# A change to a kernel

A Trainium2 kernel in raw Bass. Each change is traced through the code before it is run; then its result is given, and at the end why.

## The inputs

From the reference program:

~~~python
kernel_name = 'mk_adj_preln_d4_adj_r2_e38b14'
~~~

The reference program's inputs, by name, type and shape:

~~~text
x: float32 [64, 128, 384]
adj: float32 [64, 128, 128]
L0_gnn_Wq: float32 [384, 384]
L0_gnn_Wk: float32 [384, 384]
L0_gnn_Wv: float32 [384, 384]
L0_gnn_bv: float32 [384]
L0_gnn_Wo: float32 [384, 384]
L0_gnn_bo: float32 [384]
L1_gnn_W_left: float32 [384, 384]
L1_gnn_b_left: float32 [384]
L1_gnn_W_self: float32 [384, 384]
L1_gnn_b_self: float32 [384]
L1_gnn_W_right: float32 [384, 384]
L1_gnn_b_right: float32 [384]
L1_gnn_gamma: float32 [384]
L1_gnn_beta: float32 [384]
L2_gnn_Wl: float32 [2, 384, 384]
L2_gnn_bl: float32 [2, 384]
L2_gnn_Ws: float32 [2, 384, 384]
L2_gnn_bs: float32 [2, 384]
L2_gnn_Wr: float32 [2, 384, 384]
L2_gnn_br: float32 [2, 384]
L2_gnn_ln_w: float32 [2, 384]
L2_gnn_ln_b: float32 [2, 384]
L3_gnn_Wq: float32 [384, 384]
L3_gnn_Wk: float32 [384, 384]
L3_gnn_Wv: float32 [384, 384]
L3_gnn_bv: float32 [384]
L3_gnn_Wo: float32 [384, 384]
L3_gnn_bo: float32 [384]
~~~

## The kernel

This version passes the check below. Parts that the changes do not touch are left out, as marked.

~~~python
from contextlib import ExitStack
import concourse.bass as bass
from concourse import mybir
F32 = mybir.dt.float32
F32R = mybir.dt.float32r
ALU = mybir.AluOpType
ACT = mybir.ActivationFunctionType
AX = mybir.AxisListType
GRAPHS, NODES, FEATURES, HEADS = 64, 128, 384, 12
HEAD = FEATURES // HEADS
CHUNKS = FEATURES // 128
PER_CHUNK = HEADS // CHUNKS
GROUP = 4
GROUPS = GRAPHS // GROUP
SCORES = HEADS
BANKS_PER_GROUP = GROUP * CHUNKS
SCALE = float(FEATURES) ** -0.5
EPS_IN, EPS_OUT, EPS_SUM = 1e-5, 1e-12, 1e-10
BIAS_TIMES = {"attention0": 2.0, "attention3": 1.0}
PASSES = ("attention0", "convolution1", "convolution2a", "convolution2b", "attention3")
WEIGHTS, VECTORS = 4, 5
def build(nc, x_in, adj_in, consts_in, weights_in, vectors_in, out):
    x1 = nc.dram_tensor("x_after_0", [GRAPHS, NODES, FEATURES], F32, kind="Internal").ap()
    x2 = nc.dram_tensor("x_after_1", [GRAPHS, NODES, FEATURES], F32, kind="Internal").ap()
    h2 = nc.dram_tensor("h_inside_2", [GRAPHS, NODES, FEATURES], F32, kind="Internal").ap()
    x3 = nc.dram_tensor("x_after_2", [GRAPHS, NODES, FEATURES], F32, kind="Internal").ap()
    source = (x_in, x1, x2, h2, x3)
    residual = (x_in, x1, None, x2, x3)
    target = (x1, x2, h2, x3, out)
    with ExitStack() as ctx:
        def sb(name, shape, dtype=F32):
            return ctx.enter_context(nc.sbuf_tensor(name, shape, dtype))
        def sem(name):
            return ctx.enter_context(nc.semaphore(name))
# ... lines 35 to 38 left out
        minus_half = sb("minus_half", [128, GROUP])
        weights = sb("weights", [128, WEIGHTS, CHUNKS, FEATURES])
        weights_high = sb("weights_high", [128, WEIGHTS, CHUNKS, FEATURES], F32R)
        weights_low = sb("weights_low", [128, WEIGHTS, CHUNKS, FEATURES], F32R)
        vectors = sb("vectors", [128, 2, VECTORS, FEATURES])
        xs = sb("xs", [128, GROUP, FEATURES])
# ... lines 45 to 47 left out
        hs = sb("hs", [128, GROUP, FEATURES])
        adj = sb("adj", [128, GROUP, NODES])
        stats = sb("stats", [128, GROUP, 6])
        moments = sb("moments", [128, GROUP, 2])
        var_eps = sb("var_eps", [128, GROUP])
        neg_mean = sb("neg_mean", [128, GROUP])
        rstd = sb("rstd", [128, GROUP])
# ... lines 55 to 59 left out
        kT = sb("kT", [128, CHUNKS, GROUP, PER_CHUNK, NODES])
        values = sb("values", [128, GROUP, HEADS, 128])
# ... lines 62 to 91 left out
        bank = [ctx.enter_context(nc.psum_tensor(f"bank{i}", [128, 512], F32)) for i in range(8)]
        proj_bank, score_bank, probsT_bank = bank[0:2], bank[2:4], bank[4:6]
# ... lines 94 to 107 stand in the diff
        v_made, v_kept = sem("v_made"), sem("v_kept")
        scores_made, scores_kept = sem("scores_made"), sem("scores_kept")
        max_found, abs_found, max_taken, exp_done = sem("max_found"), sem("abs_found"), sem("max_taken"), sem("exp_done")
        sums_found, sums_inverted, sums_guarded, probs_ready = sem("sums_found"), sem("sums_inverted"), sem("sums_guarded"), sem("probs_ready")
# ... lines 112 to 124 stand in the diff
        right_made, right_kept = sem("right_made"), sem("right_kept")
        own_made, own_copied, own_kept = sem("own_made"), sem("own_copied"), sem("own_kept")
        u_max_found, u_max_scaled, u_exp_done = sem("u_max_found"), sem("u_max_scaled"), sem("u_exp_done")
        e_adj_done, denom_done, denom_inverted = sem("e_adj_done"), sem("denom_done"), sem("denom_inverted")
        attn_done, diag_done, attnT_made, attnT_kept = (
            sem("attn_done"), sem("diag_done"), sem("attnT_made"), sem("attnT_kept"))
        mix_made, mix_kept = sem("mix_made"), sem("mix_kept")
        o_bn, o_mv, o_var, o_pow, o_rstd_done = (
            sem("o_bn"), sem("o_mv"), sem("o_var"), sem("o_pow"), sem("o_rstd_done"))
# ... lines 134 to 141 stand in the diff
            return vectors[:, p % 2, v, :]
# ... lines 143 to 145 left out
        def first_group(p):
            return GROUPS if PASSES[p] == "attention3" else 0 if p == 0 else GROUPS * (p - 1)
        def is_attention(p):
# ... lines 149 to 154 stand in the diff
            with eng.Fori(1, GROUPS - 1) as i:
                body(i + n0, i, False, False)
            body(n0 + GROUPS - 1, GROUPS - 1, False, True)
        block = ctx.enter_context(nc.Block())
        @block.sync
        def _(sp):
            def graphs(dram, i):
# ... lines 162 to 229 stand in the diff
                            store(i - 1, GROUP - 1, GROUP * n, True)
# ... lines 231 to 242 stand in the diff
                pe.matmul(to, left_high, right_high, start=c == 0, stop=False)
                pe.matmul(to, left_high, right_low, start=False, stop=False)
# ... lines 245 to 254 stand in the diff
                        pe.wait_ge(hT_kept, CHUNKS * n + 1)
                    for b in range(GROUP):
                        mm = pe.transpose(proj_bank[c % 2][:, b * 128:(b + 1) * 128],
                                          hs[:, b, c * 128:(c + 1) * 128], ident)
                    mm.then_inc(hT_made, 1)
                def project_chunk(n, w, m, to, made):
# ... lines 261 to 266 left out
                    mm.then_inc(made, 1)
# ... lines 268 to 334 left out
                def body(n, i, first, last):
                    scores(n, 0, 0)
                    scores(n, 0, 1)
                    if not first:
# ... lines 339 to 344 stand in the diff
                        transpose_probs(n - 1, 2, 2)
                    project_v(n, 1)
                    if not first:
# ... lines 348 to 375 left out
                    weigh_values(n, 1, 1)
# ... lines 377 to 382 stand in the diff
                        transpose_h(n + 1, 2, False)
# ... lines 384 to 398 left out
                        project_out(n, 3)
# ... lines 400 to 414 stand in the diff
                        mm = product(to[:, 0:FEATURES], gT_high[:, b % 2, c], gT_low[:, b % 2, c],
                                     weights_high[:, w, c], weights_low[:, w, c], c)
                    mm.then_inc(made, 1)
                def transpose_attn(n, b):
                    pe.wait_ge(attn_done, GROUP * n + b + 1)
                    pe.wait_ge(attnT_kept, GROUP * n + b)
# ... lines 421 to 427 stand in the diff
                    for c in range(CHUNKS):
                        mm = pe.transpose(gT_bank[:, c * 128:(c + 1) * 128], hs[:, b, c * 128:(c + 1) * 128], ident)
                    mm.then_inc(gT_made, 1)
# ... lines 431 to 437 left out
                def mix(n, b):
                    pe.wait_ge(mix_kept, GROUP * n + b)
                    pe.wait_ge(attnT_kept, GROUP * n + b + 1)
                    pe.wait_ge(left_kept, GROUP * n + b + 1)
                    pe.matmul(mix_bank[:, 0:FEATURES], attn_leftT[:], left[:], start=True, stop=False)
                    pe.wait_ge(right_kept, GROUP * n + b + 1)
                    pe.matmul(mix_bank[:, 0:FEATURES], attn_rightT[:], right[:], start=False, stop=True
                              ).then_inc(mix_made, 1)
                def body(n, i, first, last):
# ... lines 447 to 460 stand in the diff
                gram(n0, 0)
                groups_of(pe, p, body)
            pe.wait_ge(consts_loaded, 16)
            for p in range(len(PASSES)):
                (attention if is_attention(p) else convolution)(p)
# ... lines 466 to 480 stand in the diff
                    act.copy(flat(hT_high[:, c]), proj_bank[c % 2][:, :]).then_inc(hT_rounded, 1)
                def keep_q(n, m):
                    act.wait_ge(q_made, CHUNKS * n + m + 1)
                    act.mul(flat(qT[:, m]), proj_bank[(m + 1) % 2][:, :], SCALE).then_inc(q_kept, 1)
                def keep_k(n, m):
                    act.wait_ge(k_made, CHUNKS * n + m + 1)
                    for g in (0, 1):
                        ins = act.copy(kT[g * HEAD:(g + 1) * HEAD, m, :, g],
                                       proj_bank[m % 2][g * HEAD:(g + 1) * HEAD, :].rearrange("p (b n) -> p b n", b=GROUP))
                    ins.then_inc(k_kept_act, 1)
# ... lines 491 to 493 left out
                def keep_probsT(n, b, m):
                    t = CHUNKS * b + m
                    act.wait_ge(probsT_made, BANKS_PER_GROUP * n + t + 1)
                    act.copy(flat(probsT[:, m]), probsT_bank[t % 2][:, :]).then_inc(probsT_kept, 1)
                def round_headsT(n, b):
# ... lines 499 to 505 stand in the diff
                def keep_all_probsT(n, b):
# ... lines 507 to 512 stand in the diff
                    if not first:
                        round_headsT(n - 1, 2)
                    if not first:
# ... lines 516 to 518 left out
                    if not first:
                        keep_probsT(n - 1, 3, 2)
                    if not first:
# ... lines 522 to 536 stand in the diff
                            round_hT(n + 1, c)
# ... lines 538 to 546 left out
                    else:
# ... lines 548 to 551 left out
                        round_headsT(n, 2)
# ... lines 553 to 564 stand in the diff
            def convolution(p):
                def keep_gT(n, b):
                    act.wait_ge(gT_made, GROUP * n + b + 1)
                    act.copy(flat(gT[:, b % 2]), gT_bank[:, 0:FEATURES]).then_inc(gT_kept, 1)
                    act.copy(flat(gT_high[:, b % 2]), gT_bank[:, 0:FEATURES]).then_inc(gT_rounded, 1)
                def copy_own(n, b):
                    act.wait_ge(own_made, GROUP * n + b + 1)
                    act.wait_ge(mix_kept, GROUP * n + b)
                    act.copy(own[:], own_bank[:, 0:FEATURES]).then_inc(own_copied, 1)
                def exponentials(n, b):
# ... lines 575 to 577 left out
                    act.activation(e[:], u_bank[:, 0:128], ACT.Exp, bias=neg_max_scaled[:], scale=SCALE,
                                   accum_out=e_sum[:]).then_inc(u_exp_done, 1)
                def normalise_out(count, b):
                    act.wait_ge(o_rstd_done, count)
# ... lines 582 to 587 stand in the diff
                        if more:
                            keep_gT(n1, b1)
                        if b > 0 or not first:
                            normalise_out(GROUP * n + b, (b - 1) % GROUP)
# ... lines 592 to 628 stand in the diff
                        x_of = held_x[:, b - 2]
                    pool.tensor_tensor(res[:, b], x_of, vector(p, BO), ALU.add).then_inc(res_made, 1)
                def take_max(n, b):
                    pool.wait_ge(abs_found, GROUP * n + b + 1)
                    pool.tensor_tensor(probs[:, b], probs[:, b],
                                       row_max[:, b].unsqueeze(2).to_broadcast([128, HEADS, NODES]),
                                       ALU.subtract).then_inc(max_taken, 1)
                def normalise_probs(n, b):
                    pool.wait_ge(sums_guarded, GROUP * n + b + 1)
                    pool.tensor_tensor(probs[:, b], probs[:, b],
                                       inv_kept[:, b].unsqueeze(2).to_broadcast([128, HEADS, NODES]),
                                       ALU.mult).then_inc(probs_ready, 1)
                def body(n, i, first, last):
                    for b in (0, 1):
                        keep_residual(n, b, first)
                    if not first:
                        normalise_probs(n - 1, 3)
                    take_max(n, 0)
# ... lines 647 to 654 stand in the diff
                    take_max(n, 3)
# ... lines 656 to 666 stand in the diff
                def split_gT(n, b):
                    pool.wait_ge(gT_rounded, GROUP * n + b + 1)
                    pool.tensor_tensor(flat(gT_low[:, b % 2]), flat(gT[:, b % 2]), flat(gT_high[:, b % 2]).bitcast(F32),
                                       ALU.subtract).then_inc(gT_split, 1)
                def out_deviation(count, b):
                    pool.wait_ge(o_var, count)
                    pool.tensor_tensor(o_rstd[:, b % 2:b % 2 + 1], o_var_eps[:], minus_half[:, 0:1], ALU.pow
                                       ).then_inc(o_pow, 1)
                    pool.wait_ge(o_pow, count)
                    pool.tensor_tensor(o_shift[:, b % 2:b % 2 + 1], o_neg_mean[:], o_rstd[:, b % 2:b % 2 + 1],
                                       ALU.mult).then_inc(o_rstd_done, 1)
                def scale_and_shift(count):
                    pool.wait_ge(o_normed, count)
                    pool.tensor_tensor(normed[:], normed[:], vector(p, GAMMA), ALU.mult).then_inc(o_scaled, 1)
# ... lines 681 to 686 stand in the diff
                            out_deviation(GROUP * n + b, (b - 1) % GROUP)
                        if not (last and b == GROUP - 1):
                            split_gT(n1, b1)
# ... lines 690 to 707 stand in the diff
        @block.vector
        def _(dve):
# ... lines 710 to 733 stand in the diff
                def split_hT(n, c):
                    dve.wait_ge(hT_rounded, CHUNKS * n + c + 1)
                    dve.tensor_tensor(flat(hT_low[:, c]), proj_bank[c % 2][:, :], flat(hT_high[:, c]).bitcast(F32),
                                      ALU.subtract).then_inc(hT_kept, 1)
                def keep_k(n, m):
                    dve.wait_ge(k_made, CHUNKS * n + m + 1)
                    for g in (2, 3):
                        ins = dve.tensor_copy(kT[g * HEAD:(g + 1) * HEAD, m, :, g],
                                              proj_bank[m % 2][g * HEAD:(g + 1) * HEAD, :]
                                              .rearrange("p (b n) -> p b n", b=GROUP))
                    ins.then_inc(k_kept_dve, 1)
                def split_headsT(n, b):
                    dve.wait_ge(headsT_rounded, GROUP * n + b + 1)
                    dve.tensor_tensor(flat(headsT_low[:, b % 2]), headsT_bank[:, 0:FEATURES],
                                      flat(headsT_high[:, b % 2]).bitcast(F32), ALU.subtract).then_inc(headsT_kept, 1)
# ... lines 749 to 764 left out
                def find_max(n, b):
                    dve.wait_ge(scores_kept, BANKS_PER_GROUP * n + CHUNKS * b + CHUNKS)
                    dve.tensor_reduce(row_max[:, b], probs[:, b], AX.X, ALU.max).then_inc(max_found, 1)
# ... lines 768 to 783 left out
                def body(n, i, first, last):
# ... lines 785 to 806 left out
                    invert_sums(n, 1)
# ... lines 808 to 815 stand in the diff
                    find_max(n, 2)
                    add_bias(n, 3, 2)
                    find_abs(n, 2)
# ... lines 819 to 829 stand in the diff
                        for m in range(CHUNKS):
                            keep_k(n + 1, m)
                    else:
# ... lines 833 to 837 left out
                        split_headsT(n, 2)
# ... lines 839 to 848 stand in the diff
            def convolution(p):
                BL, BR, BS, GAMMA, BETA = range(5)
                n0 = first_group(p)
                residuals = 0 if p == 1 else -GROUPS
                def keep_side(n, b, to, bank_, v, made, kept):
                    dve.wait_ge(made, GROUP * n + b + 1)
                    dve.tensor_tensor(to[:], bank_[:, 0:FEATURES], vector(p, v), ALU.add).then_inc(kept, 1)
# ... lines 856 to 859 left out
                def find_max(n, b):
                    dve.wait_ge(u_made, GROUP * n + b + 1)
                    dve.tensor_reduce(neg_max[:], u_bank[:, 0:128], AX.X, ALU.max, negate=True).then_inc(u_max_found, 1)
                def attention_rows(n, b):
                    dve.wait_ge(c_adj_loaded[b], 16 * n + 16)
                    dve.wait_ge(u_exp_done, GROUP * n + b + 1)
                    dve.tensor_tensor_reduce(out=e_adj[:], in0=e[:], in1=adj[:, b], scale=1.0, scalar=0.0,
                                             op0=ALU.mult, op1=ALU.add, accum_out=e_adj_sum[:]).then_inc(e_adj_done, 1)
# ... lines 868 to 878 left out
                def mix_own(n, b):
# ... lines 880 to 891 left out
                    dve.tensor_scalar(o_var_eps[:], o_moments[:, 1:2], EPS_OUT, None, ALU.add).then_inc(o_var, 1)
                def keep_y(n, b, count):
                    dve.wait_ge(c_y_stored[b], 16 * n)
                    if residual[p] is not None:
                        dve.wait_ge(c_res_loaded[b], 16 * (n + residuals) + 16)
                    dve.wait_ge(o_shifted, count)
                    if residual[p] is not None:
                        dve.scalar_tensor_tensor(out=ys[:, b], in0=normed[:], scalar=0.0, in1=res[:, b],
                                                 op0=ALU.max, op1=ALU.add).then_inc(c_y_kept, 1)
# ... lines 901 to 914 stand in the diff
                        if b > 0:
                            keep_y(n, b - 1, GROUP * n + b)
                        elif not first:
                            keep_y(n - 1, GROUP - 1, GROUP * n)
# ... lines 919 to 932 stand in the diff
def kernel(x, adj, L0_gnn_Wq, L0_gnn_Wk, L0_gnn_Wv, L0_gnn_bv, L0_gnn_Wo, L0_gnn_bo, L1_gnn_W_left, L1_gnn_b_left,
# ... lines 934 to 947 left out
    weights = (
# ... lines 949 to 967 left out
~~~

## The check

Each version is built for the chip and then run in the instruction-level simulator with its race detector on. The run must end, and the outputs must be finite and agree with the reference within bounds. A version can fail by a data race, a semaphore race, a deadlock, NaN or inf, wrong values, a read of memory that it has not written, or a refusal by the build. The simulator fills memory that was never written with NaN and refuses most reads of bytes that still belong to an earlier tile.

## Change 1, to the kernel above

~~~diff
--- before.py
+++ after.py
@@ -94,14 +94,16 @@
         headsT_bank, y_bank = bank[6], bank[7]
         left_bank, right_bank, own_bank, attnT_bank, gT_bank, u_bank, mix_bank = bank[0:7]
         consts_loaded = sem("consts_loaded")
-        consts_set = sem("consts_set")
-        params_loaded = [sem(f"params_loaded{p}") for p in range(len(PASSES))]
+        keys_zeroed, values_zeroed = sem("keys_zeroed"), sem("values_zeroed")
+        weight_loaded = [sem(f"weight_loaded{w}") for w in range(WEIGHTS)]
+        vectors_loaded = [sem(f"vectors_loaded{p}") for p in range(len(PASSES))]
         pass_done = sem("pass_done")
         weights_rounded, weights_split = sem("weights_rounded"), sem("weights_split")
-        a_x_loaded, a_adj_loaded, x_held = sem("a_x_loaded"), sem("a_adj_loaded"), sem("x_held")
+        x_loaded, h_made = sem("x_loaded"), sem("h_made")
+        bn_done, mv_done, var_done, pow_done, rstd_done = (
+            sem("bn_done"), sem("mv_done"), sem("var_done"), sem("pow_done"), sem("rstd_done"))
+        a_adj_loaded, x_held = sem("a_adj_loaded"), sem("x_held")
         a_y_stored = [sem(f"a_y_stored{half}") for half in range(2)]
-        a_bn, a_mv, a_var, a_rstd = sem("a_bn"), sem("a_mv"), sem("a_var"), sem("a_rstd")
-        a_pow, a_h = sem("a_pow"), sem("a_h")
         hT_made, hT_rounded, hT_kept = sem("hT_made"), sem("hT_rounded"), sem("hT_kept")
         q_made, q_kept = sem("q_made"), sem("q_kept")
         k_made, k_kept_act, k_kept_dve = sem("k_made"), sem("k_kept_act"), sem("k_kept_dve")
@@ -112,13 +114,10 @@
         probsT_made, probsT_kept = sem("probsT_made"), sem("probsT_kept")
         headsT_made, headsT_rounded, headsT_kept = sem("headsT_made"), sem("headsT_rounded"), sem("headsT_kept")
         y_made, a_y_kept, res_made = sem("y_made"), sem("a_y_kept"), sem("res_made")
-        c_x_loaded = sem("c_x_loaded")
         c_h_loaded = [sem(f"c_h_loaded{b}") for b in range(GROUP)]
         c_adj_loaded = [sem(f"c_adj_loaded{b}") for b in range(GROUP)]
         c_res_loaded = [sem(f"c_res_loaded{b}") for b in range(GROUP)]
         c_y_stored = [sem(f"c_y_stored{b}") for b in range(GROUP)]
-        c_bn, c_mv, c_var, c_rstd = sem("c_bn"), sem("c_mv"), sem("c_var"), sem("c_rstd")
-        c_pow, c_h = sem("c_pow"), sem("c_h")
         gT_made, gT_kept, gT_rounded = sem("gT_made"), sem("gT_kept"), sem("gT_rounded")
         gT_split, u_made = sem("gT_split"), sem("u_made")
         left_made, left_kept = sem("left_made"), sem("left_kept")
@@ -134,8 +133,10 @@
         o_normed, o_scaled, o_shifted, c_y_kept = (
             sem("o_normed"), sem("o_scaled"), sem("o_shifted"), sem("c_y_kept"))
         matrices = [len(ms) for ms in weights_in]
-        def params(p):
-            return 16 * (len(weights_in[p]) + len(vectors_in[p]))
+        def loads_of_weight(p, w):
+            return 16 * sum(1 for count in matrices[:p + 1] if w < count)
+        def splits_of_weight(p, w):
+            return sum(matrices[:p]) + w + 1
         def flat(ap):
             return ap.rearrange("p a b -> p (a b)")
         def vector(p, v):
@@ -149,6 +150,13 @@
             return PASSES[p].startswith("attention")
         def normalises(p):
             return PASSES[p] != "convolution2b"
+        def normalised(p, n):
+            return n - first_group(p) + GROUPS * sum(1 for q in range(p) if normalises(q))
+        def next_normalised(p, n, last):
+            if not last:
+                return normalised(p, n + 1) if normalises(p) else None
+            more = p + 1 < len(PASSES) and normalises(p + 1)
+            return normalised(p + 1, first_group(p + 1)) if more else None
         def groups_of(eng, p, body):
             n0 = first_group(p)
             body(n0, 0, True, False)
@@ -162,68 +170,88 @@
                 return dram[bass.ts(i, GROUP)].rearrange("b n d -> n b d")
             def graph(dram, i, b):
                 return dram[bass.ds(i * GROUP + b, 1)].rearrange("b n d -> (b n) d")
-            def load_params(p):
-                for w, m in enumerate(weights_in[p]):
-                    sp.dma_start(weights[:, w], m.rearrange("(c k) n -> k c n", k=128)
-                                 ).then_inc(params_loaded[p], 16)
+            def load_weight(p, w):
+                sp.dma_start(weights[:, w], weights_in[p][w].rearrange("(c k) n -> k c n", k=128)
+                             ).then_inc(weight_loaded[w], 16)
+            def load_vectors(p):
                 for v, vec in enumerate(vectors_in[p]):
-                    sp.dma_start(vector(p, v), vec.partition_broadcast(128)).then_inc(params_loaded[p], 16)
-            def attention(p):
-                n0 = first_group(p)
-                sp.dma_start(xs[:], graphs(source[p], 0)).then_inc(a_x_loaded, 16)
-                sp.dma_start(adj[:], graphs(adj_in, 0)).then_inc(a_adj_loaded, 16)
-                if p == 0:
-                    load_params(0)
+                    sp.dma_start(vector(p, v), vec.partition_broadcast(128)).then_inc(vectors_loaded[p], 16)
+            def load_next_params(p):
                 if p + 1 < len(PASSES):
                     sp.wait_ge(weights_split, sum(matrices[:p + 1]))
-                    load_params(p + 1)
+                    for w in range(matrices[p + 1]):
+                        load_weight(p + 1, w)
+                    load_vectors(p + 1)
+            def wait_stored(p, groups):
+                stored = a_y_stored if is_attention(p) else c_y_stored
+                for s in stored:
+                    sp.wait_ge(s, 16 * (first_group(p) + groups))
+            def load_x(p, i, last):
+                if last:
+                    wait_stored(p, 1)
+                    sp.dma_start(xs[:], graphs(source[p + 1], 0)).then_inc(x_loaded, 16)
+                else:
+                    sp.dma_start(xs[:], graphs(source[p], i + 1)).then_inc(x_loaded, 16)
+            def load_adj(i):
+                sp.dma_start(adj[:], graphs(adj_in, i)).then_inc(a_adj_loaded, 16)
+            def load_adj_of_graph(i, b):
+                sp.dma_start(adj[:, b], graph(adj_in, i, b)).then_inc(c_adj_loaded[b], 16)
+            def attention(p):
+                load_next_params(p)
+                if p > 0:
+                    wait_stored(p - 1, GROUPS)
                 pairs = target[p].rearrange("(i h b) n d -> h n i b d", h=2, b=2)
                 def store(n, i, half):
                     sp.wait_ge(a_y_kept, GROUP * n + 2 * half + 2)
                     sp.dma_start(pairs[half, :, i], ys[:, 2 * half:2 * half + 2]).then_inc(a_y_stored[half], 16)
                 def body(n, i, first, last):
+                    if next_normalised(p, n, last) is not None:
+                        sp.wait_ge(x_held, 2 * n + 2)
+                        load_x(p, i, last)
+                    if not first:
+                        store(n - 1, i - 1, 1)
+                    if not last or p + 1 < len(PASSES):
+                        sp.wait_ge(scores_kept, BANKS_PER_GROUP * n + BANKS_PER_GROUP)
                     if not last:
-                        sp.wait_ge(x_held, 2 * n + 2)
-                        sp.dma_start(xs[:], graphs(source[p], i + 1)).then_inc(a_x_loaded, 16)
-                    if not first:
-                        store(n - 1, i - 1, 1)
-                    if not last:
-                        sp.wait_ge(scores_kept, BANKS_PER_GROUP * n + BANKS_PER_GROUP)
-                        sp.dma_start(adj[:], graphs(adj_in, i + 1)).then_inc(a_adj_loaded, 16)
+                        load_adj(i + 1)
+                    elif p + 1 < len(PASSES):
+                        for b in range(GROUP):
+                            load_adj_of_graph(0, b)
                     store(n, i, 0)
                     if last:
                         store(n, i, 1)
                 groups_of(sp, p, body)
-                for half in range(2):
-                    sp.wait_ge(a_y_stored[half], 16 * (n0 + GROUPS))
             def convolution(p):
-                n0 = first_group(p)
-                if normalises(p):
-                    sp.dma_start(xs[:], graphs(source[p], 0)).then_inc(c_x_loaded, 16)
-                for b in range(GROUP):
-                    if not normalises(p):
-                        sp.dma_start(hs[:, b], graph(source[p], 0, b)).then_inc(c_h_loaded[b], 16)
-                    sp.dma_start(adj[:, b], graph(adj_in, 0, b)).then_inc(c_adj_loaded[b], 16)
-                    if residual[p] is not None:
+                if residual[p] is not None:
+                    for b in range(GROUP):
                         sp.dma_start(res[:, b], graph(residual[p], 0, b)).then_inc(c_res_loaded[b], 16)
-                sp.wait_ge(weights_split, sum(matrices[:p + 1]))
-                load_params(p + 1)
+                load_next_params(p)
+                wait_stored(p - 1, GROUPS)
                 def store(i, b, count, more):
                     sp.wait_ge(c_y_kept, count)
                     sp.dma_start(graph(target[p], i, b), ys[:, b]).then_inc(c_y_stored[b], 16)
                     if more and residual[p] is not None:
                         sp.dma_start(res[:, b], graph(residual[p], i + 1, b)).then_inc(c_res_loaded[b], 16)
                 def body(n, i, first, last):
-                    if not last and normalises(p):
-                        sp.wait_ge(c_h, GROUP * n + GROUP)
-                        sp.dma_start(xs[:], graphs(source[p], i + 1)).then_inc(c_x_loaded, 16)
+                    following = next_normalised(p, n, last)
+                    if following is not None:
+                        sp.wait_ge(h_made, GROUP * following)
+                        load_x(p, i, last)
                     for b in range(GROUP):
+                        sp.wait_ge(e_adj_done, GROUP * n + b + 1)
                         if not last:
-                            sp.wait_ge(e_adj_done, GROUP * n + b + 1)
-                            sp.dma_start(adj[:, b], graph(adj_in, i + 1, b)).then_inc(c_adj_loaded[b], 16)
+                            load_adj_of_graph(i + 1, b)
+                        elif not is_attention(p + 1):
+                            load_adj_of_graph(0, b)
+                        elif b == GROUP - 1:
+                            load_adj(0)
                         if not last and not normalises(p):
                             sp.wait_ge(gT_made, GROUP * n + b + 1)
                             sp.dma_start(hs[:, b], graph(source[p], i + 1, b)).then_inc(c_h_loaded[b], 16)
+                        if last and not normalises(p + 1):
+                            sp.wait_ge(gT_made, GROUP * n + b + 1)
+                            sp.wait_ge(c_y_stored[b], 16 * (first_group(p) + 1))
+                            sp.dma_start(hs[:, b], graph(source[p + 1], 0, b)).then_inc(c_h_loaded[b], 16)
                         if b > 0:
                             store(i, b - 1, GROUP * n + b, not last)
                         elif not first:
@@ -231,12 +259,17 @@
                     if last:
                         store(i, GROUP - 1, GROUP * n + GROUP, False)
                 groups_of(sp, p, body)
-                for b in range(GROUP):
-                    sp.wait_ge(c_y_stored[b], 16 * (n0 + GROUPS))
+            sp.dma_start(xs[:], graphs(x_in, 0)).then_inc(x_loaded, 16)
             sp.dma_start(consts[:], consts_in).then_inc(consts_loaded, 16)
+            for w in range(matrices[0]):
+                load_weight(0, w)
+                if w == 1:
+                    load_adj(0)
+            load_vectors(0)
             for p in range(len(PASSES)):
                 (attention if is_attention(p) else convolution)(p)
                 finish_pass(sp, p)
+            wait_stored(len(PASSES) - 1, GROUPS)
         @block.tensor
         def _(pe):
             def product(to, left_high, left_low, right_high, right_low, c):
@@ -245,10 +278,9 @@
                 return pe.matmul(to, left_low, right_high, start=False, stop=c == CHUNKS - 1)
             def attention(p):
                 WQ, WK, WV, WO = range(4)
-                pe.wait_ge(weights_split, sum(matrices[:p + 1]))
                 def transpose_h(n, c, first):
                     if c == 0:
-                        pe.wait_ge(a_h, GROUP * n + GROUP)
+                        pe.wait_ge(h_made, GROUP * normalised(p, n) + GROUP)
                     if c < 2 and not first:
                         pe.wait_ge(v_kept, GROUP * n - GROUP + 3 + c)
                     if c == 2:
@@ -339,6 +371,8 @@
                         transpose_probs(n - 1, 2, 0)
                         transpose_probs(n - 1, 2, 1)
                     scores(n, 0, 2)
+                    if first:
+                        pe.wait_ge(weights_split, splits_of_weight(p, WV))
                     project_v(n, 0)
                     if not first:
                         weigh_values(n - 1, 2, 0)
@@ -377,6 +411,8 @@
                     if not last:
                         transpose_h(n + 1, 0, False)
                         transpose_h(n + 1, 1, False)
+                    if first:
+                        pe.wait_ge(weights_split, splits_of_weight(p, WO))
                     project_out(n, 0)
                     weigh_values(n, 1, 2)
                     if not last:
@@ -400,15 +436,18 @@
                 n0 = first_group(p)
                 for c in range(CHUNKS):
                     transpose_h(n0, c, True)
+                pe.wait_ge(weights_split, splits_of_weight(p, WQ))
                 for m in range(CHUNKS):
                     project_q(n0, m)
+                pe.wait_ge(weights_split, splits_of_weight(p, WK))
                 for m in range(CHUNKS):
                     project_k(n0, m)
                 groups_of(pe, p, body)
             def convolution(p):
                 WL, WR, WS = range(3)
-                pe.wait_ge(weights_split, sum(matrices[:p + 1]))
-                def project(n, b, w, to, kept, made):
+                def project(n, b, w, to, kept, made, first):
+                    if first and b == 0:
+                        pe.wait_ge(weights_split, splits_of_weight(p, w))
                     pe.wait_ge(gT_split, GROUP * n + b + 1)
                     pe.wait_ge(kept, GROUP * n + b)
                     for c in range(CHUNKS):
@@ -421,7 +460,7 @@
                     pe.transpose(attnT_bank[:, 0:128], attn[:], ident).then_inc(attnT_made, 1)
                 def transpose_g(n, b):
                     if normalises(p):
-                        pe.wait_ge(c_h, GROUP * n + b + 1)
+                        pe.wait_ge(h_made, GROUP * normalised(p, n) + b + 1)
                     else:
                         pe.wait_ge(c_h_loaded[b], 16 * (n - first_group(p)) + 16)
                     pe.wait_ge(gT_rounded, GROUP * n + b)
@@ -447,14 +486,14 @@
                     for b in range(GROUP):
                         more = not (last and b == GROUP - 1)
                         n1, b1 = (n, b + 1) if b + 1 < GROUP else (n + 1, 0)
-                        project(n, b, WL, left_bank, left_kept, left_made)
+                        project(n, b, WL, left_bank, left_kept, left_made, first)
                         transpose_attn(n, b)
                         if more:
                             transpose_g(n1, b1)
-                        project(n, b, WR, right_bank, right_kept, right_made)
+                        project(n, b, WR, right_bank, right_kept, right_made, first)
                         if more:
                             gram(n1, b1)
-                        project(n, b, WS, own_bank, own_copied, own_made)
+                        project(n, b, WS, own_bank, own_copied, own_made, first)
                         mix(n, b)
                 n0 = first_group(p)
                 transpose_g(n0, 0)
@@ -466,15 +505,14 @@
                 finish_pass(pe, p)
         @block.scalar
         def _(act):
-            def normalise(n, b, ready, rstd_done):
+            def normalise(number, b):
                 if b == 0:
-                    act.wait_ge(rstd_done, n + 1)
+                    act.wait_ge(rstd_done, number + 1)
                 act.activation(hs[:, b], xs[:, b], ACT.Relu, bias=shift[:, b:b + 1],
-                               scale=rstd[:, b:b + 1]).then_inc(ready, 1)
-            def round_weights(p):
-                act.wait_ge(params_loaded[p], params(p))
-                for w in range(matrices[p]):
-                    act.copy(flat(weights_high[:, w]), flat(weights[:, w])).then_inc(weights_rounded, 1)
+                               scale=rstd[:, b:b + 1]).then_inc(h_made, 1)
+            def round_weight(p, w):
+                act.wait_ge(weight_loaded[w], loads_of_weight(p, w))
+                act.copy(flat(weights_high[:, w]), flat(weights[:, w])).then_inc(weights_rounded, 1)
             def attention(p):
                 def round_hT(n, c):
                     act.wait_ge(hT_made, CHUNKS * n + c + 1)
@@ -499,7 +537,7 @@
                     act.wait_ge(headsT_made, GROUP * n + b + 1)
                     act.copy(flat(headsT_high[:, b % 2]), headsT_bank[:, 0:FEATURES]).then_inc(headsT_rounded, 1)
                 def hold_x(n):
-                    act.wait_ge(a_x_loaded, 16 * n + 16)
+                    act.wait_ge(x_loaded, 16 * normalised(p, n) + 16)
                     act.wait_ge(res_made, GROUP * n + 2)
                     for b in (2, 3):
                         act.copy(held_x[:, b - 2], xs[:, b]).then_inc(x_held, 1)
@@ -507,6 +545,7 @@
                     for m in range(CHUNKS):
                         keep_probsT(n, b, m)
                 def body(n, i, first, last):
+                    following = next_normalised(p, n, last)
                     if not first:
                         keep_all_probsT(n - 1, 2)
                     hold_x(n)
@@ -522,15 +561,14 @@
                         round_headsT(n - 1, 3)
                     exponentials(n, 1)
                     keep_all_probsT(n, 0)
-                    if not last:
-                        normalise(n + 1, 0, a_h, a_rstd)
+                    if following is not None:
+                        normalise(following, 0)
                     round_headsT(n, 0)
                     keep_probsT(n, 1, 0)
                     keep_probsT(n, 1, 1)
-                    if not last:
-                        normalise(n + 1, 1, a_h, a_rstd)
-                        normalise(n + 1, 2, a_h, a_rstd)
-                        normalise(n + 1, 3, a_h, a_rstd)
+                    if following is not None:
+                        for b in (1, 2, 3):
+                            normalise(following, b)
                     keep_probsT(n, 1, 2)
                     if not last:
                         for c in range(CHUNKS):
@@ -553,12 +591,16 @@
                         keep_all_probsT(n, 3)
                         round_headsT(n, 3)
                 n0 = first_group(p)
-                for b in range(GROUP):
-                    normalise(n0, b, a_h, a_rstd)
+                round_weight(p, 0)
                 for c in range(CHUNKS):
                     round_hT(n0, c)
+                round_weight(p, 1)
                 for m in range(CHUNKS):
                     keep_q(n0, m)
+                    if m < 2:
+                        round_weight(p, 2 + m)
+                if p == 0:
+                    act.wait_ge(keys_zeroed, 1)
                 for m in range(CHUNKS):
                     keep_k(n0, m)
                 groups_of(act, p, body)
@@ -582,6 +624,7 @@
                     act.activation(normed[:], mixed[:, b % 2], ACT.Identity, bias=o_shift[:, b % 2:b % 2 + 1],
                                    scale=o_rstd[:, b % 2:b % 2 + 1]).then_inc(o_normed, 1)
                 def body(n, i, first, last):
+                    following = next_normalised(p, n, last)
                     for b in range(GROUP):
                         more = not (last and b == GROUP - 1)
                         n1, b1 = (n, b + 1) if b + 1 < GROUP else (n + 1, 0)
@@ -592,37 +635,38 @@
                         if more:
                             exponentials(n1, b1)
                         copy_own(n, b)
-                        if b == 2 and not last and normalises(p):
+                        if b == 2 and following is not None:
                             for b2 in range(GROUP):
-                                normalise(n + 1, b2, c_h, c_rstd)
+                                normalise(following, b2)
                     if last:
                         normalise_out(GROUP * n + GROUP, GROUP - 1)
                 n0 = first_group(p)
-                if normalises(p):
-                    for b in range(GROUP):
-                        normalise(n0, b, c_h, c_rstd)
+                round_weight(p, 0)
                 keep_gT(n0, 0)
+                round_weight(p, 1)
                 exponentials(n0, 0)
+                round_weight(p, 2)
                 groups_of(act, p, body)
+            for b in range(GROUP):
+                normalise(0, b)
             for p in range(len(PASSES)):
-                round_weights(p)
                 (attention if is_attention(p) else convolution)(p)
                 finish_pass(act, p)
         @block.gpsimd
         def _(pool):
-            def reciprocal_deviation(n, var_done, pow_done, rstd_done):
+            def reciprocal_deviation(n):
                 pool.wait_ge(var_done, n + 1)
                 pool.tensor_tensor(rstd[:], var_eps[:], minus_half[:], ALU.pow).then_inc(pow_done, 1)
                 pool.wait_ge(pow_done, n + 1)
                 pool.tensor_tensor(shift[:], neg_mean[:], rstd[:], ALU.mult).then_inc(rstd_done, 1)
             def attention(p):
                 BV, BO = range(2)
-                pool.wait_ge(params_loaded[p], params(p))
+                pool.wait_ge(vectors_loaded[p], 16 * len(vectors_in[p]))
                 def keep_residual(n, b, first):
                     if not first:
                         pool.wait_ge(a_y_kept, GROUP * (n - 1) + b + 1)
                     if b < 2:
-                        pool.wait_ge(a_x_loaded, 16 * n + 16)
+                        pool.wait_ge(x_loaded, 16 * normalised(p, n) + 16)
                         x_of = xs[:, b]
                     else:
                         pool.wait_ge(x_held, 2 * n + b - 1)
@@ -647,8 +691,9 @@
                     take_max(n, 1)
                     normalise_probs(n, 0)
                     normalise_probs(n, 1)
-                    if not last:
-                        reciprocal_deviation(n + 1, a_var, a_pow, a_rstd)
+                    following = next_normalised(p, n, last)
+                    if following is not None:
+                        reciprocal_deviation(following)
                     for b in (2, 3):
                         keep_residual(n, b, first)
                     take_max(n, 2)
@@ -656,11 +701,9 @@
                     normalise_probs(n, 2)
                     if last:
                         normalise_probs(n, 3)
-                reciprocal_deviation(first_group(p), a_var, a_pow, a_rstd)
                 groups_of(pool, p, body)
             def convolution(p):
                 BL, BR, BS, GAMMA, BETA = range(5)
-                pool.wait_ge(params_loaded[p], params(p))
                 def add_own_bias(n, b):
                     pool.wait_ge(own_copied, GROUP * n + b + 1)
                     pool.tensor_tensor(own[:], own[:], vector(p, BS), ALU.add).then_inc(own_kept, 1)
@@ -681,6 +724,7 @@
                     pool.wait_ge(o_scaled, count)
                     pool.tensor_tensor(normed[:], normed[:], vector(p, BETA), ALU.add).then_inc(o_shifted, 1)
                 def body(n, i, first, last):
+                    following = next_normalised(p, n, last)
                     for b in range(GROUP):
                         n1, b1 = (n, b + 1) if b + 1 < GROUP else (n + 1, 0)
                         if b > 0 or not first:
@@ -690,18 +734,19 @@
                         if b > 0 or not first:
                             scale_and_shift(GROUP * n + b)
                         add_own_bias(n, b)
-                        if b == 1 and not last and normalises(p):
-                            reciprocal_deviation(n + 1, c_var, c_pow, c_rstd)
+                        if b == 1 and following is not None:
+                            reciprocal_deviation(following)
                     if last:
                         out_deviation(GROUP * n + GROUP, GROUP - 1)
                         scale_and_shift(GROUP * n + GROUP)
-                if normalises(p):
-                    reciprocal_deviation(first_group(p), c_var, c_pow, c_rstd)
                 split_gT(first_group(p), 0)
+                pool.wait_ge(vectors_loaded[p], 16 * len(vectors_in[p]))
                 groups_of(pool, p, body)
             pool.memset(minus_half[:], -0.5)
-            pool.memset(kT[:], 0.0)
-            pool.memset(values[:], 0.0).then_inc(consts_set, 1)
+            pool.memset(kT[:], 0.0).then_inc(keys_zeroed, 1)
+            pool.wait_ge(keys_zeroed, 1)
+            reciprocal_deviation(0)
+            pool.memset(values[:], 0.0).then_inc(values_zeroed, 1)
             for p in range(len(PASSES)):
                 (attention if is_attention(p) else convolution)(p)
                 finish_pass(pool, p)
@@ -710,24 +755,28 @@
             def wait_in_memset(sem_, value):
                 dve.wait_ge(sem_, value)
                 dve.memset(spare[:], 0.0)
-            def split_weights(p):
-                dve.wait_ge(params_loaded[p], params(p))
-                for w in range(matrices[p]):
-                    dve.wait_ge(weights_rounded, sum(matrices[:p]) + w + 1)
-                    dve.tensor_tensor(flat(weights_low[:, w]), flat(weights[:, w]), flat(weights_high[:, w]).bitcast(F32),
-                                      ALU.subtract).then_inc(weights_split, 1)
-            def moments_of(n, loaded, bn, mv, var):
-                dve.wait_ge(loaded, 16 * n + 16)
+            def split_weight(p, w):
+                dve.wait_ge(weight_loaded[w], loads_of_weight(p, w))
+                dve.wait_ge(weights_rounded, splits_of_weight(p, w))
+                dve.tensor_tensor(flat(weights_low[:, w]), flat(weights[:, w]), flat(weights_high[:, w]).bitcast(F32),
+                                  ALU.subtract).then_inc(weights_split, 1)
+            def wait_stored_before(p, b):
+                if is_attention(p) and p > 0:
+                    dve.wait_ge(c_y_stored[b], 16 * (first_group(p - 1) + GROUPS))
+                elif not is_attention(p) and is_attention(p - 1):
+                    dve.wait_ge(a_y_stored[b // 2], 16 * (first_group(p - 1) + GROUPS))
+            def moments_of(n):
+                dve.wait_ge(x_loaded, 16 * n + 16)
                 for b in range(GROUP):
                     ins = dve.bn_stats(stats[:, b], xs[:, b])
-                ins.then_inc(bn, 1)
-                wait_in_memset(bn, n + 1)
+                ins.then_inc(bn_done, 1)
+                wait_in_memset(bn_done, n + 1)
                 for b in range(GROUP):
                     ins = dve.bn_aggr(moments[:, b], stats[:, b])
-                ins.then_inc(mv, 1)
-                dve.wait_ge(mv, n + 1)
+                ins.then_inc(mv_done, 1)
+                dve.wait_ge(mv_done, n + 1)
                 dve.tensor_scalar(neg_mean[:], moments[:, :, 0], -1.0, None, ALU.mult)
-                dve.tensor_scalar(var_eps[:], moments[:, :, 1], EPS_IN, None, ALU.add).then_inc(var, 1)
+                dve.tensor_scalar(var_eps[:], moments[:, :, 1], EPS_IN, None, ALU.add).then_inc(var_done, 1)
             def attention(p):
                 BV, BO = range(2)
                 n0 = first_group(p)
@@ -808,8 +857,9 @@
                     add_bias(n, 2, 2)
                     if not first:
                         keep_y(n - 1, 3)
-                    if not last:
-                        moments_of(n + 1, a_x_loaded, a_bn, a_mv, a_var)
+                    following = next_normalised(p, n, last)
+                    if following is not None:
+                        moments_of(following)
                     add_bias(n, 3, 0)
                     split_headsT(n, 0)
                     add_bias(n, 3, 1)
@@ -819,11 +869,12 @@
                     if not last:
                         split_hT(n + 1, 0)
                         split_hT(n + 1, 1)
-                    find_max(n, 3)
                     keep_y(n, 0)
                     if not last:
                         split_hT(n + 1, 2)
                         split_headsT(n, 1)
+                    find_max(n, 3)
+                    if not last:
                         find_abs(n, 3)
                         keep_y(n, 1)
                         invert_sums(n, 2)
@@ -839,10 +890,17 @@
                         keep_y(n, 2)
                         split_headsT(n, 3)
                         keep_y(n, 3)
-                moments_of(n0, a_x_loaded, a_bn, a_mv, a_var)
-                split_weights(p)
+                split_weight(p, 0)
                 for c in range(CHUNKS):
                     split_hT(n0, c)
+                for w in (1, 2, 3):
+                    split_weight(p, w)
+                dve.wait_ge(vectors_loaded[p], 16 * len(vectors_in[p]))
+                if p == 0:
+                    dve.wait_ge(keys_zeroed, 1)
+                    dve.wait_ge(values_zeroed, 1)
+                for b in range(GROUP):
+                    wait_stored_before(p, b)
                 for m in range(CHUNKS):
                     keep_k(n0, m)
                 groups_of(dve, p, body)
@@ -901,14 +959,15 @@
                     else:
                         dve.tensor_scalar(ys[:, b], normed[:], 0.0, None, ALU.max).then_inc(c_y_kept, 1)
                 def body(n, i, first, last):
+                    following = next_normalised(p, n, last)
                     for b in range(GROUP):
                         more = not (last and b == GROUP - 1)
                         n1, b1 = (n, b + 1) if b + 1 < GROUP else (n + 1, 0)
                         keep_side(n, b, left, left_bank, BL, left_made, left_kept)
                         split_attn(n, b)
                         keep_side(n, b, right, right_bank, BR, right_made, right_kept)
-                        if b == 1 and not last and normalises(p):
-                            moments_of(n + 1, c_x_loaded, c_bn, c_mv, c_var)
+                        if b == 1 and following is not None:
+                            moments_of(following)
                         if more:
                             find_max(n1, b1)
                             attention_rows(n1, b1)
@@ -919,14 +978,17 @@
                         mix_own(n, b)
                     if last:
                         keep_y(n, GROUP - 1, GROUP * n + GROUP)
-                if normalises(p):
-                    moments_of(n0, c_x_loaded, c_bn, c_mv, c_var)
-                split_weights(p)
+                split_weight(p, 0)
                 find_max(n0, 0)
+                split_weight(p, 1)
+                split_weight(p, 2)
                 attention_rows(n0, 0)
+                dve.wait_ge(vectors_loaded[p], 16 * len(vectors_in[p]))
+                for b in range(GROUP):
+                    wait_stored_before(p, b)
                 groups_of(dve, p, body)
-            dve.wait_ge(consts_set, 1)
             dve.wait_ge(consts_loaded, 16)
+            moments_of(0)
             for p in range(len(PASSES)):
                 (attention if is_attention(p) else convolution)(p)
                 finish_pass(dve, p)
~~~

### Trace

**Step 1. Hunks in order.**
- Semaphores: `consts_set`, `params_loaded`, `a_x_loaded`, `c_x_loaded` and the `a_`/`c_` moment sets go. `keys_zeroed`, `values_zeroed`, `weight_loaded[w]`, `vectors_loaded[p]`, `x_loaded`, `h_made` and `bn_done`…`rstd_done` arrive.
- Helpers: `loads_of_weight`, `splits_of_weight`, `normalised`, `next_normalised`.
- SP: loads of `xs`, `adj`, `hs` for the next pass move into the last group; store waits move after `finish_pass`.
- PE: weight waits become one per matrix; `h_made` replaces `a_h`/`c_h`.
- ACT: rounding per weight; `normalise(following, b)` crosses passes.
- Pool: `reciprocal_deviation(following)`, split memsets, vector waits.
- DVE: `split_weight`, `wait_stored_before`, moments across passes, `find_max(n, 3)` moved later.

**Step 2. Do the shared counters run without gaps?** `normalises` is false only for pass 3. `normalised(0,n)`=n gives 0..15. Pass 1 is n+16: 16..31. Pass 2 has n=16..31 and gives n-16+32: 32..47. Pass 4 has n=16..31 and gives n-16+48: 48..63. At pass 0's last group (n=15) `following`=16; pass 1's last gives 32; pass 2's last gives None; pass 3 gives None until its last, then 48. Pass 4's last gives None. `moments_of(k)` waits for `x_loaded` 16k+16, and exactly 64 loads are issued in that order. The counts agree.

**Step 3. Is `xs` overwritten while read?** Conv: `sp.wait_ge(h_made, GROUP * following)` means group following-1 is wholly normalised. For pass 3's last it is 192 = 4·48, reached in pass 2. Attention: `x_held` 2n+2 follows `res_made` 4n+2, so both the pool's reads of `xs[:, 0:2]` and the ACT copies are finished. The moments were read before `rstd_done`. Only one `x_loaded` DMA is in flight at a time, so the Trainium skill's DMA warning about two transfers sharing one semaphore is not met.

**Step 4. Does the early load read DRAM that is not yet stored?** `load_x(p, i, True)` does `wait_stored(p, 1)`. Pass 0: both `a_y_stored` at 16. Could a later store's partial increments meet this? The store of group n follows `a_y_kept` for n; the printed conv `keep_y` waits `c_y_stored[b], 16 * n` before writing, so stores on one semaphore are serial. The attention `keep_y` is left out. Even so, at n=15 a stale group 0 would need a `ys` half rewritten without its store. The rest of x1 is read after `wait_stored(p - 1, GROUPS)`. Residual group 0 is loaded before that wait: for p=1 it is x1 group 0, covered by `wait_stored(0, 1)` on the same queue; for p=3 it is x2, fully waited for at the start of pass 2.

**Step 5. `ys` across passes.** SP no longer waits for stores before `finish_pass`, so the next pass could overwrite `ys` under a store. Pass 1: DVE waits `a_y_stored[b // 2]` ≥ 256 through `wait_stored_before`. Pass 4: `c_y_stored[b]` ≥ 16·(32+16)=768. Passes 2 and 3: `keep_y` itself waits `16 * n` with n=16 or 32, which is every store of the pass before. Closed for all four.

**Step 6. `hs`.** Conv last group, b=2: ACT has run `keep_gT(n, 3)`, which waits `gT_made` 4n+4, so PE has read all four graphs before `normalise(following, b2)` writes. Attention last: `hs` was read by `transpose_h(n, …)`, and `round_hT(n, c)` had waited for those. Pass 2's last: the DMA into `hs[:, b]` waits `gT_made` 4n+b+1 and `c_y_stored[b]` ≥ 16·17, the h2 group 0 store. `c_h_loaded[b]` then stands at 16, and pass 3 at n=32 waits for 16.

**Step 7. `adj`.** `a_adj_loaded`: one start load plus 15 in pass 0, then one at pass 3's last b=3, making 17, the value needed at n=16. `c_adj_loaded[b]`: pass 0's last gives 1 for n=0; pass 1's last gives the 17th for n=16. The overwrites wait for `scores_kept` 12n+12 or `e_adj_done` 4n+b+1; at b=3 the latter covers all four graphs.

**Step 8. Weights and vectors.** With 4,3,3,3,4 matrices (names in the signature and in the pass code), `loads_of_weight(4, 3)`=32, matching two loads of slot 3. Reloads wait until all splits of pass p are done, each behind its rounding. `splits_of_weight(p, w)` is used before WQ and WK in the prologue, before WV and WO in `first`, and before WL, WR, WS in `first` at b=0. `weights_high` is rewritten only past `finish_pass`, whose body is left out; it was the boundary before as well, and nothing printed alters its calls. `vectors[:, p % 2]` for p+1 is loaded after splits of pass p, hence after pass p-1.

**Step 9. Can the prologue lock?** Attention: PE transposes 0 and 1; the third needs `hT_kept`, from DVE after `split_weight(p, 0)`, from ACT's first `round_weight`. Then q0 is projected; ACT keeps q0 and rounds weight 2, keeps q1 and rounds weight 3, keeps q2. DVE splits 1, 2, 3 in the same order, needing nothing later. Then `keep_k`. Conv: ACT does 0, gT, 1, exponentials, 2; DVE does 0, max, 1, 2, rows. SP waits for these splits, but their inputs were loaded in the previous pass. No cycle appears.

**Step 10. Last group chains.** Conv last b=1: DVE waits for `x_loaded` of `following`; SP issues it at body start, needing only an old `h_made` and the first stores. SP's new `e_adj_done` wait at the last b=3 needs `attention_rows(n, 3)`, issued at DVE b=2, before `keep_y(n, 2)`. It advances. Attention last keeps the steps for `following` where non-last groups have them.

**Step 11. Start.** `kT` writers ACT and DVE wait for `keys_zeroed`; DVE also waits for `values_zeroed`. The writer of `values` is left out, but ACT's printed body has no call for it. `minus_half` precedes the `kT` memset, and `pool.wait_ge(keys_zeroed, 1)` stands before the first pow. This is the same core and partitions, so the GPSIMD warning about other cores' partitions does not bite.

**Step 12. `find_max(n, 3)` later.** It now follows `split_hT(n + 1, 2)` and `split_headsT(n, 1)`, which need graph 1's heads and the next h, not graph 3's maximum. `find_abs(n, 3)` was already behind them. Its body is left out; the two are now adjacent.

**Step 13. Weighing.** No fault is found. The riskiest new access is the read of the next pass's first group while this pass still runs, closed by `wait_stored(p, 1)`; next is `ys` reuse, closed by `wait_stored_before`. Doubt remains over `finish_pass` and `find_abs`, which are unseen. The forecast is that the version will pass.

Verdict before the run: it passes the check (chance of passing: 85 in 100).

### Result

The version passed the check.

## Why change 1 passed

A near version failed with a data race:

~~~text
RaceCondition: Single-core race (core 0)
READ(minus_half) without proper synchronization with prior op WRITE(minus_half) which is Pool instruction #5, but this READ is only synchronized with Pool instructions through #4.
Prior Instruction I-6041 :  PL Memset out=[dt.float32@minus_half_set:[[4, 128], [1, 4]]] mode=Const constant=3204448256 
Current Instruction I-6044 :  PL TensorTensor wait:S[var_done]>=1 out=[dt.float32@rstd_set:[[4, 128], [1, 4]]] in=[dt.float32@var_eps_set:[[4, 128], [1, 4]], dt.float32@minus_half_set:[[4, 128], [1, 4]]] op=AluOpType.pow  update:S[pow_done]++1
~~~

From that version to this one:

~~~diff
--- before.py
+++ after.py
@@ -745,4 +745,5 @@
             pool.memset(minus_half[:], -0.5)
             pool.memset(kT[:], 0.0).then_inc(keys_zeroed, 1)
+            pool.wait_ge(keys_zeroed, 1)
             reciprocal_deviation(0)
             pool.memset(values[:], 0.0).then_inc(values_zeroed, 1)
~~~

The place that could most easily break is the first `rstd` on Pool. `reciprocal_deviation(0)` reads `minus_half`, written by `pool.memset(minus_half[:], -0.5)`, which increments nothing.

In the kernel before the change the order went through another engine. DVE ran `dve.wait_ge(consts_set, 1)` before any moments, and Pool's last memset raised `consts_set`. So the variance semaphore Pool waited for already implied that its memsets had finished.

The change removes that wait. DVE now runs `moments_of(0)` after `consts_loaded` only, so `var_done` says nothing about Pool's memsets.

The near version's message names exactly this pair. I-6044, the pow, has `wait:S[var_done]>=1`, yet its read is synchronized only through Pool instruction #4, while the write of `minus_half`, I-6041, is #5. The one differing line is `pool.wait_ge(keys_zeroed, 1)`. The increment sits on the `kT` memset that follows the `minus_half` memset on Pool, and the pass shows that the checker takes this wait as covering both.

The deciding rule comes from the message: program order on Pool does not order a read behind an earlier write without a wait or an explicit drain. `xs`, `ys` and `adj` across passes are held by `wait_stored`, `wait_stored_before`, the `c_y_stored` wait in the convolution `keep_y`, `x_held`, `h_made`, `scores_kept` and `e_adj_done`.

On a chip. No chip run of this version is shown, and a pass in the simulator leaves that open.

The trace in hindsight. The forecast was right. Step 11 decided it by quoting `pool.wait_ge(keys_zeroed, 1)` before the first pow. Its added reason, "same core and partitions", is not what protects the read: the message shows the checker demands the wait. It also missed that removing `consts_set` took away the old order.

Step 9 is false for pass 0: "their inputs were loaded in the previous pass"; those weights are loaded on SP before the pass loop. No lock follows.

Recounted and right: 64 loads of `xs`, `h_made` 192, waits of 256 and 768, 17 loads on each adjacency counter by n=16, and a count of 32 for weight slot 3.

Steps 4, 8, 11 and 12 rested partly on left-out lines: attention's `keep_y`, `finish_pass`, the writer of `values`, and `find_abs`. The pass settles these for the simulator only.

To carry over. When a start-up wait on another engine is removed or a first use moves earlier, find each constant whose memset carries no increment and check that its first reader, even on the same Pool queue, still waits, itself or through another engine's wait, on a semaphore raised by that memset or a later one, or stands behind an explicit drain.
